# Start-up reordered: gate rows loaded in two parts, the W1 high half split on the Vector engine, first group's attention chain rescheduled

A Trainium2 kernel in raw Bass, reviewed for correctness before it was run.

## The reference

~~~python
import numpy as np
import jax
import jax.numpy as jnp
def _softmax(x, axis=-1):
    return jax.nn.softmax(x, axis=axis)
def _gelu(x):
    return jax.nn.gelu(x, approximate=True)
def _silu(x):
    return jax.nn.silu(x)
def _sigmoid(x):
    return jax.nn.sigmoid(x)
def _layernorm(x, axis=-1, eps=1e-05):
    m = jnp.mean(x, axis=axis, keepdims=True)
    v = jnp.var(x, axis=axis, keepdims=True)
    return (x - m) / jnp.sqrt(v + eps)
def _scatter_add(tgt, idx, src, axis=0):
    return tgt.at[idx].add(src)
def _segment_sum(src, seg, n):
    return jax.ops.segment_sum(src, seg, n)
kernel_name = 'mk_adaln_d1_jaxref_r8_e93e4c'
def setup_inputs(seed: int=0):
    np.random.seed(seed)
    _w = jnp.asarray
    def _L0_attn_setup():
        import jax, jax.numpy as jnp
        import numpy as np
        B, T, D = (4, 512, 128)
        EPS = 1e-06
        key = jax.random.key(seed)
        ks = jax.random.split(key, 9)
        s = 0.02
        f32 = jnp.float32
        return {'x_seq': jax.random.normal(ks[0], (B, T, D), f32), 'W_q': jax.random.normal(ks[1], (D, D), f32) * s, 'b_q': jax.random.normal(ks[2], (D,), f32) * s, 'W_k': jax.random.normal(ks[3], (D, D), f32) * s, 'b_k': jax.random.normal(ks[4], (D,), f32) * s, 'W_v': jax.random.normal(ks[5], (D, D), f32) * s, 'b_v': jax.random.normal(ks[6], (D,), f32) * s, 'W_a': jax.random.normal(ks[7], (D, D), f32) * s, 'b_a': jax.random.normal(ks[8], (D,), f32) * s}
    _L0_attn_in = _L0_attn_setup()
    def _L0_ffn_setup():
        import jax, jax.numpy as jnp
        import numpy as np
        B, S, D, H, E, K = (4, 128, 128, 256, 8, 2)
        key = jax.random.key(seed)
        ks = jax.random.split(key, 5)
        s = 0.02
        return {'x': jax.random.normal(ks[0], (B, S, D), jnp.float32), 'W1': jax.random.normal(ks[1], (E, H, D), jnp.float32) * s, 'b1': jnp.zeros((E, H), jnp.float32), 'W2': jax.random.normal(ks[2], (E, D, H), jnp.float32) * s, 'b2': jnp.zeros((E, D), jnp.float32), 'Wg': jax.random.normal(ks[3], (E, D), jnp.float32) * s, 'bg': jnp.zeros((E,), jnp.float32)}
    _L0_ffn_in = _L0_ffn_setup()
    _L0_c = _w((lambda *s: np.random.randn(*s).astype(np.float32) * 0.05)(16, 128))
    _L0_wmod = _w((lambda *s: np.random.randn(*s).astype(np.float32) * 0.05)(128, 6 * 128) * 128 ** (-0.5))
    _d = {'L0_attn_x_seq': _L0_attn_in['x_seq'], 'L0_attn_W_q': _L0_attn_in['W_q'], 'L0_attn_b_q': _L0_attn_in['b_q'], 'L0_attn_W_k': _L0_attn_in['W_k'], 'L0_attn_b_k': _L0_attn_in['b_k'], 'L0_attn_W_v': _L0_attn_in['W_v'], 'L0_attn_b_v': _L0_attn_in['b_v'], 'L0_attn_W_a': _L0_attn_in['W_a'], 'L0_attn_b_a': _L0_attn_in['b_a'], 'L0_ffn_W1': _L0_ffn_in['W1'], 'L0_ffn_b1': _L0_ffn_in['b1'], 'L0_ffn_W2': _L0_ffn_in['W2'], 'L0_ffn_b2': _L0_ffn_in['b2'], 'L0_ffn_Wg': _L0_ffn_in['Wg'], 'L0_ffn_bg': _L0_ffn_in['bg'], 'L0_c': _L0_c, 'L0_wmod': _L0_wmod}
    _x0 = _d['L0_attn_x_seq']
    _d['L0_attn_x_seq'] = jax.random.normal(jax.random.fold_in(jax.random.key(seed), 1), (16, 256, 128), dtype=_x0.dtype)
    del _x0
    return _d
def reference(L0_attn_x_seq, L0_attn_W_q, L0_attn_b_q, L0_attn_W_k, L0_attn_b_k, L0_attn_W_v, L0_attn_b_v, L0_attn_W_a, L0_attn_b_a, L0_ffn_W1, L0_ffn_b1, L0_ffn_W2, L0_ffn_b2, L0_ffn_Wg, L0_ffn_bg, L0_c, L0_wmod):
    def _L0_attn_ref(x_seq, W_q, b_q, W_k, b_k, W_v, b_v, W_a, b_a):
        import jax, jax.numpy as jnp
        import numpy as np
        B, T, D = (4, 512, 128)
        EPS = 1e-06
        q = jax.nn.relu(x_seq @ W_q.T + b_q)
        k = jax.nn.relu(x_seq @ W_k.T + b_k)
        v = x_seq @ W_v.T + b_v
        A = jax.nn.sigmoid(x_seq @ W_a.T + b_a)
        log_g = jax.lax.cumsum(jnp.log(A + 1e-06), axis=1, reverse=True)
        wk = k * jnp.exp(log_g)
        scores = jnp.einsum('btd,bsd->bts', q, wk)
        Tn = x_seq.shape[1]
        mask = jnp.tril(jnp.ones((Tn, Tn), bool))
        scores = jnp.where(mask, scores, 0.0)
        num = jnp.einsum('bts,bsd->btd', scores, v)
        denom = scores.sum(-1, keepdims=True) + EPS
        return num / denom
    def _L0_ffn_ref(x, W1, b1, W2, b2, Wg, bg):
        import jax, jax.numpy as jnp
        import numpy as np
        B, S, D, H, E, K = (4, 128, 128, 256, 8, 2)
        b, s, d = x.shape
        xt = x.reshape(-1, d)
        gate_logits = xt @ Wg.T + bg
        w, idx = jax.lax.top_k(gate_logits, K)
        w = jax.nn.softmax(w, axis=1)
        h = jax.nn.relu(jnp.einsum('td,ehd->eth', xt, W1) + b1[:, None, :])
        y = jnp.einsum('eth,eoh->eto', h, W2) + b2[:, None, :]
        comb = (jax.nn.one_hot(idx, E, dtype=xt.dtype) * w[..., None]).sum(axis=1)
        out = jnp.einsum('eto,te->to', y, comb)
        return out.reshape(b, s, d)
    x = L0_attn_x_seq
    mod = (_silu(L0_c) @ L0_wmod).reshape(L0_c.shape[0], 6, 1, -1)
    sa, ca, ga, sb, cb, gb = (mod[:, 0], mod[:, 1], mod[:, 2], mod[:, 3], mod[:, 4], mod[:, 5])
    ga = (2 * (ga >= 0) - 1) * jnp.maximum(jnp.abs(ga), 0.25)
    gb = (2 * (gb >= 0) - 1) * jnp.maximum(jnp.abs(gb), 0.25)
    h = _layernorm(x, axis=-1) * (1 + ca) + sa
    x = x + ga * _L0_attn_ref(h, L0_attn_W_q, L0_attn_b_q, L0_attn_W_k, L0_attn_b_k, L0_attn_W_v, L0_attn_b_v, L0_attn_W_a, L0_attn_b_a)
    h = _layernorm(x, axis=-1) * (1 + cb) + sb
    x = x + gb * _L0_ffn_ref(h, L0_ffn_W1, L0_ffn_b1, L0_ffn_W2, L0_ffn_b2, L0_ffn_Wg, L0_ffn_bg)
    return x
_drawn_inputs = setup_inputs
def setup_inputs(seed=0):
    import zlib
    import numpy as np
    out = dict(_drawn_inputs(seed))
    spreads = {'L0_ffn_b1': (0.0, 0.8), 'L0_ffn_b2': (0.0, 0.456), 'L0_ffn_bg': (0.0, 0.717)}
    factors = {'L0_attn_W_q': 8.0,
     'L0_attn_b_q': 48.165,
     'L0_attn_W_k': 8.0,
     'L0_attn_b_k': 60.669,
     'L0_attn_W_v': 6.253,
     'L0_attn_b_v': 8.0,
     'L0_attn_W_a': 8.0,
     'L0_attn_b_a': 8.0,
     'L0_ffn_W1': 7.168,
     'L0_ffn_W2': 5.469,
     'L0_ffn_Wg': 3.318}
    for name, (base, spread) in spreads.items():
        noise = np.random.default_rng([zlib.crc32(name.encode()), seed]).standard_normal(out[name].shape)
        drawn = base * np.exp(spread * noise) if base else spread * noise
        out[name] = jnp.asarray(drawn.astype(out[name].dtype))
    for name, factor in factors.items():
        out[name] = (out[name] * factor).astype(out[name].dtype)
    return out
~~~

## The kernel before

This version passed the check below.

Parts that the change does not touch are left out, as marked.

~~~python
from contextlib import ExitStack
import concourse.bass as bass
from concourse import mybir
F32 = mybir.dt.float32
F32R = mybir.dt.float32r
ALU = mybir.AluOpType
ACT = mybir.ActivationFunctionType
AX = mybir.AxisListType
P = 128
B, S, D = 16, 256, 128
E, H = 8, 256
HB = H // P
T = B * S
TG = 4 * P
G = T // TG
J = TG // P
BG = TG // S
JB = S // P
VW = D + 4
SEQUENCES = [slice(b * S, (b + 1) * S) for b in range(BG)]
COLUMNS = B + 3 + E * HB + E
SC = S + P
LN_EPS = 1e-5
DEN_EPS = 1e-6
LOG_EPS = 1e-6
A_LEAST = -69.0
G_LEAST = 0.25
def adaln_block(nc, x, w_att, columns, rows, w1t, w2t, b2, wmod, out, gate_rows):
    ctx = ExitStack()
    with ctx:
        def sb(name, shape, dt=F32):
            return ctx.enter_context(nc.sbuf_tensor(name, shape, dt))
        def sem(name):
            return ctx.enter_context(nc.semaphore(name))
        x_all = sb("x_all", [P, G * J, D])
        gates = sb("gates", [P, B, 2, D])
        mod = sb("mod", [P, 4, B])
        watt = sb("watt", [P, 4, D])
        watt_hi = sb("watt_hi", [P, 3, D], F32R)
        watt_lo = sb("watt_lo", [P, 3, D], F32R)
        w1 = sb("w1", [P, E * H])
        w1_hi = sb("w1_hi", [P, E * H], F32R)
        w1_lo = sb("w1_lo", [P, E * H], F32R)
        w2 = sb("w2", [P, E, HB, D])
# ... lines 45 to 73 left out
        mv_in = sb("mv_in", [P, J, 2])
        var_in = sb("var_in", [P, J])
        rstd_in = sb("rstd_in", [P, J])
        xn_in = sb("xn_in", [P, J, D])
        x2 = sb("x2", [P, J, D])
# ... lines 79 to 91 left out
        qT = sb("qT", [P, TG])
        kT = sb("kT", [P, TG])
        wkT = sb("wkT", [P, TG])
        v = sb("v", [P, J, VW])
        scores = sb("scores", [P, BG, SC])
        den = sb("den", [P, J])
        rden = sb("rden", [P, J])
        logits = sb("logits", [P, J, E])
        top = sb("top", [P, J, 8])
        gap = sb("gap", [P, J])
        p_gap = sb("p_gap", [P, J])
        p_sum = sb("p_sum", [P, J])
        share1 = sb("share1", [P, J])
        share2 = sb("share2", [P, J])
        larger = sb("larger", [P, J, E, E])
        equal = sb("equal", [P, J, E, E])
        rank = sb("rank", [P, J, E])
        comb1 = sb("comb1", [P, J, E])
        comb2 = sb("comb2", [P, J, E])
        comb = sb("comb", [P, J, E])
        comb_hi = sb("comb_hi", [P, J, E], F32R)
        comb_halves = sb("comb_halves", [P, 2, J, 2, E])
        combT = sb("combT", [P, P], F32R)
        relu = sb("relu", [P, 2, HB, TG])
        acc = sb("acc", [P, J, D])
        scaled = sb("scaled", [P, J, D])
        def bank(name):
            return ctx.enter_context(nc.psum_tensor(name, [P, 512], F32))
        z_ps = [bank("z0"), bank("z1")]
        y_ps = [bank("y0"), bank("y1")]
        bank_a, bank_b, bank_c, bank_d = bank("bank_a"), bank("bank_b"), bank("bank_c"), bank("bank_d")
        def halves_of(ps):
            return [ps[:, b * S:(b + 1) * S] for b in range(BG)]
        FIRST_XN1 = [bank_a[:, 0:S], bank_c[:, 0:S]]
        FIRST_A = [bank_b[:, 0:S], y_ps[1][:, 0:S]]
        FIRST_XN2 = [bank_b[:, 0:S], bank_c[:, 0:S]]
        def needed(g, b, apart):
            return BG * g + (b + 1 if apart else BG)
        in_columns, in_rows, in_wmod, in_x0, in_watt, in_b2, in_w1, in_w2, in_rest = (
            sem(n) for n in ("in_columns", "in_rows", "in_wmod", "in_x0", "in_watt", "in_b2", "in_w1", "in_w2", "in_rest"))
        pool_step, pool_const, b2_zero, v_ones = (sem(n) for n in ("pool_step", "pool_const", "b2_zero", "v_ones"))
        c_exp_done, silu_done, mod_mm, gate_mm, mod_ready, gate_step, g_ready, g_stored, g_loaded = (
            sem(n) for n in ("c_exp_done", "silu_done", "mod_mm", "gate_mm", "mod_ready", "gate_step", "g_ready",
                             "g_stored", "g_loaded"))
        watt_split, w1_high, w1_split, once_step = sem("watt_split"), sem("w1_high"), sem("w1_split"), sem("once_step")
        var1, rstd1, xn1, xn1_T, h1_act, h1_split = (
            sem(n) for n in ("var1", "rstd1", "xn1", "xn1_T", "h1_act", "h1_split"))
        a_mm, k_mm, q_mm, v_mm = sem("a_mm"), sem("k_mm"), sem("q_mm"), sem("v_mm")
        a_clamped, a_exp_done, a_logs, log_g_done, decay_done = (
            sem(n) for n in ("a_clamped", "a_exp_done", "a_logs", "log_g_done", "decay_done"))
        k_done, q_done, v_done, wk_done = sem("k_done"), sem("q_done"), sem("v_done"), sem("wk_done")
        s_mm, s_masked, av_mm = sem("s_mm"), sem("s_masked"), sem("av_mm")
        var2, rstd2, xn2, xn2_T, h2_act, h2_split = (
            sem(n) for n in ("var2", "rstd2", "xn2", "xn2_T", "h2_act", "h2_split"))
        logits_mm, gap_done, gap_exp, comb_done, comb_T, combT_done, b2_mm = (
            sem(n) for n in ("logits_mm", "gap_done", "gap_exp", "comb_done", "comb_T", "combT_done", "b2_mm"))
        z_mm, relu_done, y_mm, acc_step, acc_free, result, stored = (
            sem(n) for n in ("z_mm", "relu_done", "y_mm", "acc_step", "acc_free", "result", "stored"))
        mod_taken, v_gated, x2_kept, norm_step = (sem(n) for n in ("mod_taken", "v_gated", "x2_kept", "norm_step"))
        in_x1, halved, b2_split, last_rows, last_step = (
            sem(n) for n in ("in_x1", "halved", "b2_split", "last_rows", "last_step"))
        att_step, route_step, rank_done, comb1_done = (
            sem(n) for n in ("att_step", "route_step", "rank_done", "comb1_done"))
        B2_AFTER = 5
        ACC_STEPS = E * J + 1
        def acc_steps(e):
            return (e + 1) * J + (e > B2_AFTER)
        x_dram = x.rearrange("(n p) d -> p n d", p=P)
        out_dram = out.rearrange("(n p) d -> p n d", p=P)
        block = ctx.enter_context(nc.Block())
        @block.sync
        def _(sp):
            sp.dma_start(x_all[:, 0:J, :], x_dram[:, 0:J, :]).then_inc(in_x0, 16)
            sp.dma_start(watt[:].rearrange("p m n -> p (m n)"), w_att).then_inc(in_watt, 16)
            sp.dma_start(x_all[:, J:2 * J, :], x_dram[:, J:2 * J, :]).then_inc(in_x1, 16)
            sp.dma_start(w1[:], w1t).then_inc(in_w1, 16)
            sp.dma_start(w2[:].rearrange("p e h n -> p (e h n)"), w2t).then_inc(in_w2, 16)
            sp.dma_start(x_all[:, 2 * J:G * J, :], x_dram[:, 2 * J:G * J, :]).then_inc(in_rest, 16)
            sp.wait_ge(b2_zero, 1)
            for j in range(J):
                for row in (2 * E * j, P // 2 + 2 * E * j):
                    sp.dma_start(b2d[row:row + 2 * E, j, :], b2).then_inc(in_b2, 16)
            sp.wait_ge(g_ready, 1)
            sp.dma_start(gate_rows, g_out[:]).then_inc(g_stored, 16)
            sp.wait_ge(g_stored, 16)
            sp.dma_start(gates[:].rearrange("p b m n -> p (b m n)"),
                         gate_rows.rearrange("b n -> (b n)").partition_broadcast(P)).then_inc(g_loaded, 16)
            with sp.Fori(0, G - 1) as g:
                sp.wait_ge(result, g + 1)
                sp.dma_start(out_dram[:, bass.ts(g, J), :], x_all[:, bass.ts(g, J), :]).then_inc(stored, 16)
            for b in range(BG):
                rows = slice((G - 1) * J + b * JB, (G - 1) * J + (b + 1) * JB)
                sp.wait_ge(last_rows, b + 1)
                sp.dma_start(out_dram[:, rows, :], x_all[:, rows, :]).then_inc(stored, 16)
            sp.wait_ge(stored, 16 * (G - 1 + BG))
        @block.gpsimd
        def _(pool):
            nc.gpsimd.memset(b2d[:], 0.0).then_inc(b2_zero, 1)
            nc.gpsimd.memset(ident[:], 1.0).then_inc(pool_step, 1)
            nc.gpsimd.memset(causal[:], 1.0).then_inc(pool_step, 1)
            nc.gpsimd.memset(before[:], 1.0).then_inc(pool_step, 1)
            nc.gpsimd.memset(half_power[:], -0.5).then_inc(pool_const, 1)
            nc.gpsimd.memset(log_bias[:], 1.0 + LOG_EPS).then_inc(pool_const, 1)
            nc.gpsimd.memset(v[:], 1.0).then_inc(v_ones, 1)
            nc.gpsimd.memset(scaled[:], 0.0).then_inc(acc_free, 1)
            pool.wait_ge(pool_step, 3)
            nc.gpsimd.affine_select(out=ident[:], in_=ident[:], compare_op=ALU.is_equal, fill=0.0, base=0,
                                    pattern=[[1, P]], channel_multiplier=-1).then_inc(pool_const, 1)
            for first in (0, S):
                nc.gpsimd.affine_select(out=causal[:, first:first + P], in_=causal[:, first:first + P],
                                        compare_op=ALU.is_ge, fill=0.0, base=0,
                                        pattern=[[1, P]], channel_multiplier=-1).then_inc(pool_const, 1)
            nc.gpsimd.affine_select(out=before[:], in_=before[:], compare_op=ALU.is_gt, fill=0.0, base=0,
                                    pattern=[[1, E], [-1, E]], channel_multiplier=0).then_inc(pool_const, 1)
            def rstd_of(g, var, var_ready, parts, power, rstd_done):
                for i in range(parts):
                    tiles = slice(i * J // parts, (i + 1) * J // parts)
                    pool.wait_ge(var_ready, parts * g + i + 1)
                    nc.gpsimd.tensor_tensor(power[:, tiles], var[:, tiles], half_power[:, tiles],
                                            ALU.pow).then_inc(rstd_done, 1)
            def gate_of(g, which):
                return gates[:, bass.ts(g, BG), which, :].unsqueeze(2).to_broadcast([P, BG, JB, D])
            def gate_v(g):
                pool.wait_ge(v_done, g + 1)
                rows = v[:].rearrange("p (b j) d -> p b j d", b=BG)[:, :, :, 0:D]
                nc.gpsimd.tensor_tensor(rows, rows, gate_of(g, 0), ALU.mult).then_inc(v_gated, 1)
            def finish(g):
                pool.wait_ge(x2_kept, g + 1)
                pool.wait_ge(acc_step, ACC_STEPS * (g + 1))
                nc.gpsimd.tensor_tensor(scaled[:].rearrange("p (b j) d -> p b j d", b=BG),
                                        acc[:].rearrange("p (b j) d -> p b j d", b=BG), gate_of(g, 1),
                                        ALU.mult).then_inc(acc_free, 1)
                pool.wait_ge(acc_free, g + 2)
                nc.gpsimd.tensor_tensor(x_all[:, bass.ts(g, J), :], scaled[:], x_all[:, bass.ts(g, J), :],
                                        ALU.add).then_inc(result, 1)
                pool.wait_ge(result, g + 1)
            def experts(g, following, preparing):
                if following:
                    gate_v(g + 1)
                if preparing:
                    rstd_of(g + 2, var_in, var1, 1, rstd_in, rstd1)
                if following:
                    rstd_of(g + 1, var_eps, var2, BG, rstd, rstd2)
                if following:
                    finish(g)
            pool.wait_ge(pool_const, 6)
            rstd_of(0, var_in, var1, 1, rstd_in, rstd1)
            pool.wait_ge(in_w1, 16)
            nc.gpsimd.tensor_copy(w1_hi[:], w1[:]).then_inc(w1_high, 1)
            pool.wait_ge(g_loaded, 16)
            gate_v(0)
            rstd_of(1, var_in, var1, 1, rstd_in, rstd1)
            rstd_of(0, var_eps, var2, BG, rstd, rstd2)
            with pool.Fori(0, G - 2) as g:
                experts(g, True, True)
            experts(G - 2, True, False)
        @block.scalar
        def _(act):
            act.dma_start(column_data[:], columns).then_inc(in_columns, 16)
            act.dma_start(wm[:].rearrange("p m n -> p (m n)"), wmod).then_inc(in_wmod, 16)
            nc.scalar.preload_act_table_set("natural_log_exp_and_others")
            act.dma_start(row_data[:], rows.partition_broadcast(P)).then_inc(in_rows, 16)
            act.wait_ge(in_columns, 16)
            nc.scalar.activation(c_exp[:], c_in, ACT.Exp, scale=-1.0).then_inc(c_exp_done, 1)
            def modulate(g, dst, ready, places, apart, shift, done):
                for b in range(BG):
                    act.wait_ge(ready, needed(g, b, apart))
                    nc.scalar.activation(dst[:, b * S:(b + 1) * S], places[b], ACT.Identity,
                                         scale=mod_now[:, shift + 1, b:b + 1],
                                         bias=mod_now[:, shift, b:b + 1]).then_inc(done, 1)
            def h1_of(g, places, apart=False):
                act.wait_ge(mod_taken, g + 1)
                modulate(g, h1, xn1_T, places, apart, 0, h1_act)
            def a_of(g):
                for b, cols in enumerate(SEQUENCES):
                    act.wait_ge(a_clamped, BG * g + b + 1)
                    nc.scalar.activation(a_exp[:, cols], a_in[:, cols], ACT.Exp, scale=-1.0).then_inc(a_exp_done, 1)
                for b, cols in enumerate(SEQUENCES):
                    act.wait_ge(a_exp_done, BG * g + b + 1)
                    nc.scalar.activation(a_up[:, cols], a_exp[:, cols], ACT.Ln, scale=LOG_EPS,
                                         bias=log_bias[:]).then_inc(a_logs, 1)
                    nc.scalar.activation(a_down[:, cols], a_exp[:, cols], ACT.Ln, scale=1.0, bias=1.0).then_inc(a_logs, 1)
            def k_of(g):
                act.wait_ge(k_mm, g + 1)
                nc.scalar.activation(kT[:], bank_c[:], ACT.Relu, bias=bqka[:, 1:2]).then_inc(k_done, 1)
            def q_of(g):
                act.wait_ge(q_mm, g + 1)
                nc.scalar.activation(qT[:], bank_d[:], ACT.Relu, bias=bqka[:, 0:1]).then_inc(q_done, 1)
            def decay_of(g):
                for b, cols in enumerate(SEQUENCES):
                    act.wait_ge(log_g_done, BG * g + b + 1)
                    nc.scalar.activation(decay[:, cols], log_g[:, cols], ACT.Exp).then_inc(decay_done, 1)
            def h2_of(g, places, apart=False):
                modulate(g, h2, xn2_T, places, apart, 2, h2_act)
                nc.scalar.copy(x_all[:, bass.ts(g, J), :], x2[:]).then_inc(x2_kept, 1)
            def gap_of(g):
                act.wait_ge(gap_done, g + 1)
                nc.scalar.activation(p_gap[:], gap[:], ACT.Exp).then_inc(gap_exp, 1)
            def relu_of(g, e):
                for hb in range(HB):
                    act.wait_ge(z_mm, HB * (E * g + e) + hb + 1)
                    nc.scalar.activation(relu[:, e % 2, hb, :], z_ps[hb][:], ACT.Relu,
                                         bias=b1[:, HB * e + hb:HB * e + hb + 1]).then_inc(relu_done, 1)
            def experts(g, following):
                for e in range(E):
                    relu_of(g, e)
                    if e == 0:
                        gap_of(g)
                        if following:
                            h1_of(g + 1, halves_of(bank_a))
                    if following and e == 2:
                        a_of(g + 1)
                        k_of(g + 1)
                    if following and e == 3:
                        q_of(g + 1)
                        decay_of(g + 1)
                    if following and e == E - 1:
                        h2_of(g + 1, halves_of(bank_b))
            act.wait_ge(pool_const, 6)
            h1_of(0, FIRST_XN1, True)
            a_of(0)
            k_of(0)
            q_of(0)
            decay_of(0)
            h2_of(0, FIRST_XN2, True)
            with act.Fori(0, G - 1) as g:
                experts(g, True)
            experts(G - 1, False)
        ATT_STEPS = 3 * J + 3 * BG
        NORM_STEPS = 2 * J
        ROUTE_STEPS = J + 9
        @block.vector
        def _(dve):
            once = [0]
            def after_once(instruction):
                once[0] += 1
                instruction.then_inc(once_step, 1)
                dve.wait_ge(once_step, once[0])
            att_count, route_count = [0], [0]
            def att_signal(instruction):
                att_count[0] += 1
                instruction.then_inc(att_step, 1)
            def att_wait(g):
                dve.wait_ge(att_step, ATT_STEPS * g + att_count[0])
            def att_hold(g):
                att_wait(g)
                nc.vector.memset(carrier[:], 0.0)
            def route_signal(instruction):
                route_count[0] += 1
                instruction.then_inc(route_step, 1)
            def route_wait(g):
                dve.wait_ge(route_step, ROUTE_STEPS * g + route_count[0])
            def normalise(g, rows, at, mean_var, power, rstd_ready, parts, dst, done):
                for j in range(J):
                    if j % (J // parts) == 0:
                        dve.wait_ge(rstd_ready, parts * g + j * parts // J + 1)
                    nc.vector.tensor_scalar(dst[:, j, :], rows[:, at + j, :], mean_var[:, j, 0:1], power[:, j:j + 1],
                                            ALU.subtract, ALU.mult).then_inc(done, 1)
            def measure_in(g):
                for j in range(J):
                    nc.vector.bn_stats(stats_in[:, j, :], x_all[:, g * J + j, :]).then_inc(norm_step, 1)
                dve.wait_ge(norm_step, NORM_STEPS * g + J)
                nc.vector.memset(carrier[:], 0.0)
                for j in range(J):
                    nc.vector.bn_aggr(mv_in[:, j, :], stats_in[:, j, :]).then_inc(norm_step, 1)
                dve.wait_ge(norm_step, NORM_STEPS * (g + 1))
                nc.vector.tensor_scalar_add(var_in[:], mv_in[:, :, 1], LN_EPS).then_inc(var1, 1)
            def normalise_in(g):
                normalise(g, x_all, g * J, mv_in, rstd_in, rstd1, 1, xn_in, xn1)
            def take_mod(g):
                nc.vector.tensor_copy(mod_now[:], mod[:, :, bass.ts(g, BG)]).then_inc(mod_taken, 1)
            def split_h1(g):
                att_count[0] = 0
                for b, cols in enumerate(SEQUENCES):
# ... lines 366 to 368 left out
                    nc.vector.tensor_tensor(h1_lo[:, cols], h1[:, cols], h1_hi[:, cols].bitcast(F32),
                                            ALU.subtract).then_inc(h1_split, 1)
            def clamp_a(g, places, apart=False):
                for b, cols in enumerate(SEQUENCES):
                    dve.wait_ge(a_mm, needed(g, b, apart))
                    nc.vector.tensor_scalar(a_in[:, cols], places[b], bqka[:, 2:3], A_LEAST, ALU.add,
                                            ALU.max).then_inc(a_clamped, 1)
            def v_of(g):
                dve.wait_ge(v_mm, g + 1)
                nc.vector.tensor_tensor(v[:, :, 0:D], bank_a[:].rearrange("p (j d) -> p j d", j=J),
                                        bv.unsqueeze(1).to_broadcast([P, J, D]), ALU.add).then_inc(v_done, 1)
            def sum_logs(g):
                for b in range(BG):
                    dve.wait_ge(a_logs, 2 * (BG * g + b + 1))
                    back = slice(b * S + S - 1, b * S - 1 if b else None, -1)
                    nc.vector.tensor_tensor_scan(log_g[:, back], a_up[:, back], a_down[:, back], 0.0,
                                                 ALU.add, ALU.subtract).then_inc(log_g_done, 1)
            def decay_k(g):
                dve.wait_ge(k_done, g + 1)
                for b, cols in enumerate(SEQUENCES):
# ... lines 389 to 394 left out
            def add_attention(g):
# ... lines 396 to 398 left out
                for b, ps in enumerate((bank_d, bank_a)):
                    tiles = slice(b * JB, (b + 1) * JB)
                    dve.wait_ge(av_mm, BG * g + b + 1)
                    att_signal(nc.vector.tensor_scalar_add(
# ... lines 403 to 406 left out
                    for j in range(JB):
                        t = b * JB + j
                        att_signal(nc.vector.scalar_tensor_tensor(
                            out=x2[:, t, :], in0=ps[:, j * S:j * S + D], scalar=rden[:, t:t + 1],
                            in1=x_all[:, g * J + t, :], op0=ALU.mult, op1=ALU.add))
                        x2_step.append(att_count[0])
                for b in range(BG):
                    tiles = slice(b * JB, (b + 1) * JB)
                    for j in range(b * JB, (b + 1) * JB):
                        dve.wait_ge(att_step, ATT_STEPS * g + x2_step[j])
# ... lines 417 to 422 left out
                assert att_count[0] == ATT_STEPS, att_count
            def normalise_x2(g):
                normalise(g, x2, 0, mv, rstd, rstd2, BG, xn, xn2)
            def split_h2(g):
# ... lines 427 to 502 left out
            def experts(g, following, preparing):
# ... lines 504 to 509 left out
                if following:
                    clamp_a(g + 1, halves_of(bank_b))
                add_expert(g, 1)
                if following:
# ... lines 514 to 516 left out
                if following:
                    sum_logs(g + 1)
                if preparing:
                    normalise_in(g + 2)
                if following:
                    decay_k(g + 1)
                add_expert(g, 2)
                dve.wait_ge(comb_done, g + 1)
# ... lines 525 to 531 left out
                if following:
                    normalise_x2(g + 1)
                copy_combT(g)
                add_expert(g, 5)
# ... lines 536 to 540 left out
            def finish_last():
                g = G - 1
                dve.wait_ge(x2_kept, G)
                dve.wait_ge(acc_free, G)
                dve.wait_ge(result, G - 1)
                for b in range(BG):
                    rows = slice(b * JB, (b + 1) * JB)
                    both = slice(g * J + b * JB, g * J + (b + 1) * JB)
                    dve.wait_ge(acc_step, ACC_STEPS * g + acc_steps(E - 1) - J + (b + 1) * JB)
                    nc.vector.tensor_tensor(scaled[:, rows, :], acc[:, rows, :],
                                            gates[:, g * BG + b, 1, :].unsqueeze(1).to_broadcast([P, JB, D]),
                                            ALU.mult).then_inc(last_step, 1)
                    dve.wait_ge(last_step, b + 1)
                    nc.vector.tensor_tensor(x_all[:, both, :], scaled[:, rows, :], x_all[:, both, :],
                                            ALU.add).then_inc(last_rows, 1)
            def split_w1_low(i):
                cols = slice(i * E * H // 4, (i + 1) * E * H // 4)
                nc.vector.tensor_tensor(w1_lo[:, cols], w1[:, cols], w1_hi[:, cols].bitcast(F32),
                                        ALU.subtract).then_inc(w1_split, 1)
            dve.wait_ge(in_x0, 16)
            measure_in(0)
            dve.wait_ge(c_exp_done, 1)
            after_once(nc.vector.tensor_scalar_add(c_den[:], c_exp[:], 1.0))
            after_once(nc.vector.reciprocal(c_rec[:], c_den[:]))
            nc.vector.tensor_tensor(c_silu[:], c_in, c_rec[:], ALU.mult).then_inc(silu_done, 1)
            normalise_in(0)
            dve.wait_ge(in_watt, 16)
            after_once(nc.vector.tensor_copy(watt_hi[:], watt[:, 0:3, :]))
            nc.vector.tensor_tensor(watt_lo[:], watt[:, 0:3, :], watt_hi[:].bitcast(F32),
                                    ALU.subtract).then_inc(watt_split, 1)
            dve.wait_ge(mod_mm, 1)
            mod_ps = z_ps[0][:, 0:4 * B].rearrange("p (m b) -> p m b", m=4)
            nc.vector.tensor_copy(mod[:, 0:3:2, :], mod_ps[:, 0:3:2, :]).then_inc(mod_ready, 1)
            nc.vector.tensor_scalar_add(mod[:, 1:4:2, :], mod_ps[:, 1:4:2, :], 1.0).then_inc(mod_ready, 1)
            dve.wait_ge(mod_ready, 2)
            take_mod(0)
            dve.wait_ge(gate_mm, 1)
            g_ps = y_ps[0][0:B, 0:2 * D]
            after_once(nc.vector.tensor_copy(g_raw[:], g_ps))
            nc.vector.tensor_scalar(g_sign[:], g_raw[:], 0.0, 2.0, ALU.is_ge, ALU.mult).then_inc(gate_step, 1)
            after_once(nc.vector.scalar_tensor_tensor(out=g_neg[:], in0=g_raw[:], scalar=-1.0, in1=g_raw[:],
                                                      op0=ALU.mult, op1=ALU.max))
            after_once(nc.vector.tensor_scalar_max(g_mag[:], g_neg[:], G_LEAST))
            dve.wait_ge(gate_step, 1)
            nc.vector.scalar_tensor_tensor(out=g_out[:], in0=g_sign[:], scalar=-1.0, in1=g_mag[:],
                                           op0=ALU.add, op1=ALU.mult).then_inc(g_ready, 1)
            split_h1(0)
            dve.wait_ge(in_x1, 16)
            measure_in(1)
            clamp_a(0, FIRST_A, True)
            dve.wait_ge(in_rows, 16)
            dve.wait_ge(v_ones, 1)
            v_of(0)
            sum_logs(0)
            dve.wait_ge(w1_high, 1)
            split_w1_low(0)
            decay_k(0)
            split_w1_low(1)
            split_w1_low(2)
            dve.wait_ge(pool_const, 6)
            mask_scores(0)
            normalise_in(1)
            add_attention(0)
            split_w1_low(3)
            normalise_x2(0)
            dve.wait_ge(in_b2, 16 * 2 * J)
            after_once(nc.vector.tensor_copy(b2_halves[:], b2d[:]))
            split_h2(0)
            nc.vector.tensor_tensor(b2_halves[P // 2:], b2d[P // 2:], b2_halves[P // 2:].bitcast(F32),
                                    ALU.subtract).then_inc(b2_split, 1)
            dve.wait_ge(in_rest, 16)
            with dve.Fori(0, G - 2) as g:
                experts(g, True, True)
            experts(G - 2, True, False)
            experts(G - 1, False, False)
            finish_last()
        @block.tensor
        def _(pe):
            def mm(dst, lhsT, rhs, start=True, stop=True):
                return nc.tensor.matmul(dst, lhsT, rhs, start=start, stop=stop)
            def in_halves(dst, w_hi, w_lo, m_hi, m_lo):
                mm(dst, w_hi, m_hi, stop=False)
                mm(dst, w_hi, m_lo, start=False, stop=False)
                return mm(dst, w_lo, m_hi, start=False)
            def transpose_rows(g, rows, ready, places, done):
                for b in range(BG):
                    pe.wait_ge(ready, J * g + (b + 1) * JB)
                    for j in range(JB):
                        last = nc.tensor.transpose(places[b][:, j * P:(j + 1) * P], rows[:, b * JB + j, :], ident[:])
                    last.then_inc(done, 1)
            def a_and_k(g, places):
                for b in range(BG):
                    cols = slice(b * S, (b + 1) * S)
                    pe.wait_ge(h1_split, BG * g + b + 1)
                    in_halves(places[b], watt_hi[:, 2, :], watt_lo[:, 2, :], h1_hi[:, cols], h1_lo[:, cols]).then_inc(a_mm, 1)
                in_halves(bank_c[:], watt_hi[:, 1, :], watt_lo[:, 1, :], h1_hi[:], h1_lo[:]).then_inc(k_mm, 1)
            def v_of(g):
                for j in range(J):
                    last = mm(bank_a[:, j * D:(j + 1) * D], h1[:, j * P:(j + 1) * P], watt[:, 3, :])
                last.then_inc(v_mm, 1)
            def q_of(g):
                in_halves(bank_d[:], watt_hi[:, 0, :], watt_lo[:, 0, :], h1_hi[:], h1_lo[:]).then_inc(q_mm, 1)
            def scores_of(g):
                pe.wait_ge(q_done, g + 1)
                for b, ps in enumerate((bank_b, bank_c)):
                    t0 = b * S
                    pe.wait_ge(wk_done, BG * g + b + 1)
                    mm(ps[:, 0:S], wkT[:, t0:t0 + P], qT[:, t0:t0 + S])
                    mm(ps[:, S:SC], wkT[:, t0 + P:t0 + S], qT[:, t0 + P:t0 + S]).then_inc(s_mm, 1)
# ... lines 650 to 671 left out
            def hidden(g, e):
                for hb in range(HB):
                    if e > 0:
                        pe.wait_ge(relu_done, HB * (E * g + e - 1) + hb + 1)
                    w = slice((HB * e + hb) * P, (HB * e + hb + 1) * P)
                    in_halves(z_ps[hb][:], w1_hi[:, w], w1_lo[:, w], h2_hi[:], h2_lo[:]).then_inc(z_mm, 1)
            def expert_out(g, e):
                pe.wait_ge(relu_done, HB * (E * g + e) + HB)
# ... lines 680 to 688 left out
            def experts(g, following):
                hidden(g, 0)
                if following:
                    transpose_rows(g + 1, xn_in, xn1, halves_of(bank_a), xn1_T)
                hidden(g, 1)
                expert_out(g, 0)
                hidden(g, 2)
                if following:
                    a_and_k(g + 1, halves_of(bank_b))
                expert_out(g, 1)
                hidden(g, 3)
                if following:
                    v_of(g + 1)
                    q_of(g + 1)
                expert_out(g, 2)
                hidden(g, 4)
                expert_out(g, 3)
                if following:
                    scores_of(g + 1)
                hidden(g, 5)
                if following:
                    values_of(g + 1)
                expert_out(g, 4)
                hidden(g, 6)
                transpose_comb(g)
                expert_out(g, 5)
                hidden(g, 7)
                b2_of(g)
                if following:
                    transpose_rows(g + 1, xn, xn2, halves_of(bank_b), xn2_T)
                expert_out(g, 6)
                expert_out(g, 7)
                if following:
                    logits_of(g + 1)
                    pe.wait_ge(h2_split, 2 * BG * (g + 2))
            pe.wait_ge(in_wmod, 16)
            pe.wait_ge(silu_done, 1)
            for i, chunk in enumerate((0, 1, 3, 4)):
                last = mm(z_ps[0][:, i * B:(i + 1) * B], wm[:, chunk, :], c_silu[:])
            last.then_inc(mod_mm, 1)
            for i, chunk in enumerate((2, 5)):
                last = mm(y_ps[0][0:B, i * D:(i + 1) * D], c_silu[:], wm[:, chunk, :])
            last.then_inc(gate_mm, 1)
            pe.wait_ge(pool_const, 6)
            transpose_rows(0, xn_in, xn1, FIRST_XN1, xn1_T)
            pe.wait_ge(watt_split, 1)
            a_and_k(0, FIRST_A)
            v_of(0)
            q_of(0)
            scores_of(0)
            values_of(0)
            transpose_rows(0, xn, xn2, FIRST_XN2, xn2_T)
            pe.wait_ge(in_columns, 16)
            logits_of(0)
            pe.wait_ge(h2_split, 2 * BG)
            pe.wait_ge(w1_split, 4)
            pe.wait_ge(in_w2, 16)
            pe.wait_ge(b2_split, 1)
            with pe.Fori(0, G - 1) as g:
                experts(g, True)
            experts(G - 1, False)
def kernel(**inputs):
    import numpy as np
    import concourse.bacc as bacc
    from concourse.bass_utils import run_bass_kernel_spmd
    def a(name):
        return np.asarray(inputs["L0_" + name])
    arrays = {
        "x": a("attn_x_seq").reshape(T, D),
        "w_att": np.concatenate([a(f"attn_W_{m}").T for m in "qkav"], axis=1),
        "columns": np.concatenate([a("c").T, np.stack([a(f"attn_b_{m}") for m in "qka"], axis=1),
                                   a("ffn_b1").reshape(E * HB, P).T, a("ffn_Wg").T], axis=1),
        "rows": np.concatenate([a("attn_b_v"), a("ffn_bg")]),
        "w1t": a("ffn_W1").transpose(2, 0, 1).reshape(D, E * H),
        "w2t": a("ffn_W2").reshape(E, D, HB, P).transpose(3, 0, 2, 1).reshape(P, E * HB * D),
        "b2": np.concatenate([a("ffn_b2")] * 2),
        "wmod": a("wmod"),
    }
    arrays = {name: np.ascontiguousarray(value) for name, value in arrays.items()}
    nc = bacc.Bacc("TRN2", target_bir_lowering=False, num_devices=1)
    args = {name: nc.dram_tensor(f"{name}_dram", value.shape, F32, kind="ExternalInput").ap()
            for name, value in arrays.items()}
    out = nc.dram_tensor("out_dram", (T, D), F32, kind="ExternalOutput").ap()
    gate_rows = nc.dram_tensor("gate_rows", (B, 2 * D), F32, kind="Internal").ap()
    adaln_block(nc, out=out, gate_rows=gate_rows, **args)
    got = run_bass_kernel_spmd(nc, [{f"{name}_dram": value for name, value in arrays.items()}], core_ids=[0])
    return got.results[0]["out_dram"].reshape(B, S, D)
~~~

## The change

The change shortens the prologue before the expert loop. The broadcast of the gate rows is split so that the two sequences of group 0 arrive first, and the bulk load of the remaining `x` rows is queued behind that small part. The rounding of W1 to its high half moves from GpSimd to the Vector engine, and the low-half pieces fill gaps in the attention chain. Q and the decay are brought forward on the Tensor and Scalar engines so that the first scores start sooner.

~~~diff
--- before.py
+++ after.py
@@ -132,9 +132,9 @@
         pool_step, pool_const, b2_zero, v_ones = (sem(n) for n in ("pool_step", "pool_const", "b2_zero", "v_ones"))
         c_exp_done, silu_done, mod_mm, gate_mm, mod_ready, gate_step, g_ready, g_stored, g_loaded = (
             sem(n) for n in ("c_exp_done", "silu_done", "mod_mm", "gate_mm", "mod_ready", "gate_step", "g_ready",
                              "g_stored", "g_loaded"))
-        watt_split, w1_high, w1_split, once_step = sem("watt_split"), sem("w1_high"), sem("w1_split"), sem("once_step")
+        watt_split, w1_split, once_step = sem("watt_split"), sem("w1_split"), sem("once_step")
         var1, rstd1, xn1, xn1_T, h1_act, h1_split = (
             sem(n) for n in ("var1", "rstd1", "xn1", "xn1_T", "h1_act", "h1_split"))
         a_mm, k_mm, q_mm, v_mm = sem("a_mm"), sem("k_mm"), sem("q_mm"), sem("v_mm")
         a_clamped, a_exp_done, a_logs, log_g_done, decay_done = (
@@ -165,18 +165,20 @@
             sp.dma_start(watt[:].rearrange("p m n -> p (m n)"), w_att).then_inc(in_watt, 16)
             sp.dma_start(x_all[:, J:2 * J, :], x_dram[:, J:2 * J, :]).then_inc(in_x1, 16)
             sp.dma_start(w1[:], w1t).then_inc(in_w1, 16)
             sp.dma_start(w2[:].rearrange("p e h n -> p (e h n)"), w2t).then_inc(in_w2, 16)
-            sp.dma_start(x_all[:, 2 * J:G * J, :], x_dram[:, 2 * J:G * J, :]).then_inc(in_rest, 16)
             sp.wait_ge(b2_zero, 1)
             for j in range(J):
                 for row in (2 * E * j, P // 2 + 2 * E * j):
                     sp.dma_start(b2d[row:row + 2 * E, j, :], b2).then_inc(in_b2, 16)
             sp.wait_ge(g_ready, 1)
             sp.dma_start(gate_rows, g_out[:]).then_inc(g_stored, 16)
             sp.wait_ge(g_stored, 16)
-            sp.dma_start(gates[:].rearrange("p b m n -> p (b m n)"),
-                         gate_rows.rearrange("b n -> (b n)").partition_broadcast(P)).then_inc(g_loaded, 16)
+            for some in (slice(0, BG), slice(BG, B)):
+                sp.dma_start(gates[:, some].rearrange("p b m n -> p (b m n)"),
+                             gate_rows[some, :].rearrange("b n -> (b n)").partition_broadcast(P)).then_inc(g_loaded, 16)
+                if some.start == 0:
+                    sp.dma_start(x_all[:, 2 * J:G * J, :], x_dram[:, 2 * J:G * J, :]).then_inc(in_rest, 16)
             with sp.Fori(0, G - 1) as g:
                 sp.wait_ge(result, g + 1)
                 sp.dma_start(out_dram[:, bass.ts(g, J), :], x_all[:, bass.ts(g, J), :]).then_inc(stored, 16)
             for b in range(BG):
@@ -235,14 +237,13 @@
                 if following:
                     finish(g)
             pool.wait_ge(pool_const, 6)
             rstd_of(0, var_in, var1, 1, rstd_in, rstd1)
-            pool.wait_ge(in_w1, 16)
-            nc.gpsimd.tensor_copy(w1_hi[:], w1[:]).then_inc(w1_high, 1)
+            rstd_of(1, var_in, var1, 1, rstd_in, rstd1)
             pool.wait_ge(g_loaded, 16)
             gate_v(0)
-            rstd_of(1, var_in, var1, 1, rstd_in, rstd1)
             rstd_of(0, var_eps, var2, BG, rstd, rstd2)
+            pool.wait_ge(g_loaded, 2 * 16)
             with pool.Fori(0, G - 2) as g:
                 experts(g, True, True)
             experts(G - 2, True, False)
         @block.scalar
@@ -310,10 +311,10 @@
             act.wait_ge(pool_const, 6)
             h1_of(0, FIRST_XN1, True)
             a_of(0)
             k_of(0)
+            decay_of(0)
             q_of(0)
-            decay_of(0)
             h2_of(0, FIRST_XN2, True)
             with act.Fori(0, G - 1) as g:
                 experts(g, True)
             experts(G - 1, False)
@@ -584,26 +585,27 @@
             dve.wait_ge(gate_step, 1)
             nc.vector.scalar_tensor_tensor(out=g_out[:], in0=g_sign[:], scalar=-1.0, in1=g_mag[:],
                                            op0=ALU.add, op1=ALU.mult).then_inc(g_ready, 1)
             split_h1(0)
+            clamp_a(0, FIRST_A, True)
             dve.wait_ge(in_x1, 16)
             measure_in(1)
-            clamp_a(0, FIRST_A, True)
+            sum_logs(0)
             dve.wait_ge(in_rows, 16)
             dve.wait_ge(v_ones, 1)
+            normalise_in(1)
+            decay_k(0)
             v_of(0)
-            sum_logs(0)
-            dve.wait_ge(w1_high, 1)
-            split_w1_low(0)
-            decay_k(0)
-            split_w1_low(1)
-            split_w1_low(2)
+            dve.wait_ge(in_w1, 16)
+            after_once(nc.vector.tensor_copy(w1_hi[:], w1[:]))
             dve.wait_ge(pool_const, 6)
             mask_scores(0)
-            normalise_in(1)
+            split_w1_low(0)
+            split_w1_low(1)
             add_attention(0)
+            split_w1_low(2)
+            normalise_x2(0)
             split_w1_low(3)
-            normalise_x2(0)
             dve.wait_ge(in_b2, 16 * 2 * J)
             after_once(nc.vector.tensor_copy(b2_halves[:], b2d[:]))
             split_h2(0)
             nc.vector.tensor_tensor(b2_halves[P // 2:], b2d[P // 2:], b2_halves[P // 2:].bitcast(F32),
@@ -732,10 +734,10 @@
             pe.wait_ge(pool_const, 6)
             transpose_rows(0, xn_in, xn1, FIRST_XN1, xn1_T)
             pe.wait_ge(watt_split, 1)
             a_and_k(0, FIRST_A)
+            q_of(0)
             v_of(0)
-            q_of(0)
             scores_of(0)
             values_of(0)
             transpose_rows(0, xn, xn2, FIRST_XN2, xn2_T)
             pe.wait_ge(in_columns, 16)
~~~

## The check

The check is the build for the chip, then a run in the instruction-level simulator with its race detector on. The run must end, and the outputs must be finite and agree with the reference within bounds. The ways it can end:

A. it passes
B. a data race: two accesses to the same memory (SBUF, PSUM or DRAM) that nothing orders, a PSUM bank conflict among them
C. a semaphore race: a wait that different increments can meet, or an increment or clear that is not ordered with a wait and can change what the wait sees
D. deadlock or hang: instructions wait on each other for ever, whether the build finds the cycle, the simulator stops, or the run times out
E. NaN or inf turns up in an output or on the way
F. wrong values: finite, but they differ from the reference by more than the check allows
G. a read of memory that was never written or still holds another tile's data, or an access out of bounds
H. the build refuses the kernel: no space, an operand or instruction that the hardware rules do not allow, or a check of the builder such as low-precision accumulation
I. the chip stops the program with an error

## The review, before the run

**Gate load, `gates` and `g_loaded`.** SP now issues two DMAs that both end in `.then_inc(g_loaded, 16)`. The first fills `gates[:, 0:2]` and the second fills `gates[:, 2:16]`. Between them SP issues only the `x_all` load on `in_rest`, and it waits on nothing, so both gate DMAs can be in flight together.

GpSimd does `pool.wait_ge(g_loaded, 16)` and then `gate_v(0)`, which reads `gates[:, 0:2, 0, :]`. The semaphore can reach 32. The value 16 can come from the first DMA alone, from the second alone, or from a mixture such as 10 + 6. The Trainium skill's page "DMA: Bandwidth & Descriptors" says that each participating engine posts its own increment. It adds that completion is not FIFO per issuing engine, and that two in-flight DMAs on one semaphore can satisfy the earlier wait too soon. Issuing both from SP is therefore no ordering.

The later `pool.wait_ge(g_loaded, 2 * 16)` is a full total and is sound for the loop. The intermediate 16 is not. Other DMA semaphores are waited on only at their totals: `in_b2` at `16 * 2 * J`, `stored` at `16 * (G - 1 + BG)`, and separate `in_x0`, `in_x1`, `in_rest`. This wait deserves the least trust.

**`w1_hi`.** Vector waits `in_w1` 16, copies, and `after_once` waits for the copy before any `split_w1_low`. PE reads both halves after `w1_split` 4, which follows on the same engine. `once_step` counts match, because the counter advances with each call. The f32r copy has the same form as the existing `watt_hi` copy. Safe.

**`rstd_in`, `var_in`, `mv_in`.** `rstd_of(1, ...)` now comes before the gate wait. It waits `var1` 2, from `measure_in(1)`. That follows `split_h1(0)`, whose inputs need all of `normalise_in(0)` and the transposes. No old value is still being read.

**`xn_in`.** `normalise_in(1)` moves earlier, but it follows `sum_logs(0)`. Its chain runs through `a_logs`, `a_clamped` and `a_mm` back to PE work issued after the group 0 transposes. Safe.

**PSUM.**
- `bank_d` takes Q before V; nothing used it earlier, and `scores_of` waits `q_done` before `values_of` can write it.
- `bank_a` takes V after `h1_split` 2, hence after Scalar read the transposed rows.
- `bank_b` is rewritten by the scores after `wk_done`, which comes after `clamp_a`.
- `bank_c` is rewritten after `k_done`, through `wk_done`.
- `values_of` is not shown in full; its waits are unchanged by the edit.

**Deadlock.**
- Vector's `normalise_in(1)` needs `rstd1` 2, and GpSimd gives that before `gate_v(0)`, which itself needs the later `v_done`. The order is consistent.
- Scalar runs `k_of`, `decay_of`, `q_of`. Vector's `decay_k` needs only the first two, and PE needs `q_done` only for the scores.
- The `in_rest` load now sits behind `g_ready` and `g_stored`. Vector raises `g_ready` well before its own wait on `in_rest`, so no cycle forms.

**Shapes and bounds.** `gates[:, some]` covers 2 and 14 sequences, and `gate_rows[some, :]` has 512 and 3584 elements. Both flatten contiguously and match per partition. The two destinations are disjoint.

**Later readers of `gates`.** The loop's `gate_of` follows the wait for 32. `finish_last` on Vector waits for `result`, which GpSimd raises after that wait.

**Numerics.** No formula changes, and `v_ones` and `in_rows` are still awaited before `v_of(0)`.

The remaining doubt is whether the detector treats DMAs of one queue as ordered, in which case this passes. It might also report the gate read itself as a data race rather than the ambiguous wait.

Chances: A 17%, B 7%, C 70%, D 2%, E 0.5%, F 1.5%, G 1%, H 0.5%, I 0.5%.

Forecast: C

## The result

The version failed with a semaphore race.

~~~text
SemaphoreRace: Pool (I-121) waits for semaphore $121 g_loaded >= 16, which can be met by SP (I-69) (incremented it to 16) and also by SP (I-71) (incremented it to 32): on hardware the wait may pass after either.
~~~

## The repair

A later version passed the same check. Against the failing version:

~~~diff
--- before.py
+++ after.py
@@ -127,18 +127,19 @@
         FIRST_XN2 = [bank_b[:, 0:S], bank_c[:, 0:S]]
         def needed(g, b, apart):
             return BG * g + (b + 1 if apart else BG)
         in_columns, in_rows, in_wmod, in_x0, in_watt, in_b2, in_w1, in_w2, in_rest = (
             sem(n) for n in ("in_columns", "in_rows", "in_wmod", "in_x0", "in_watt", "in_b2", "in_w1", "in_w2", "in_rest"))
         pool_step, pool_const, b2_zero, v_ones = (sem(n) for n in ("pool_step", "pool_const", "b2_zero", "v_ones"))
         c_exp_done, silu_done, mod_mm, gate_mm, mod_ready, gate_step, g_ready, g_stored, g_loaded = (
             sem(n) for n in ("c_exp_done", "silu_done", "mod_mm", "gate_mm", "mod_ready", "gate_step", "g_ready",
                              "g_stored", "g_loaded"))
+        g0_loaded = sem("g0_loaded")
         watt_split, w1_split, once_step = sem("watt_split"), sem("w1_split"), sem("once_step")
         var1, rstd1, xn1, xn1_T, h1_act, h1_split = (
             sem(n) for n in ("var1", "rstd1", "xn1", "xn1_T", "h1_act", "h1_split"))
         a_mm, k_mm, q_mm, v_mm = sem("a_mm"), sem("k_mm"), sem("q_mm"), sem("v_mm")
         a_clamped, a_exp_done, a_logs, log_g_done, decay_done = (
             sem(n) for n in ("a_clamped", "a_exp_done", "a_logs", "log_g_done", "decay_done"))
         k_done, q_done, v_done, wk_done = sem("k_done"), sem("q_done"), sem("v_done"), sem("wk_done")
         s_mm, s_masked, av_mm = sem("s_mm"), sem("s_masked"), sem("av_mm")
         var2, rstd2, xn2, xn2_T, h2_act, h2_split = (
@@ -167,21 +168,21 @@
             sp.dma_start(w1[:], w1t).then_inc(in_w1, 16)
             sp.dma_start(w2[:].rearrange("p e h n -> p (e h n)"), w2t).then_inc(in_w2, 16)
             sp.wait_ge(b2_zero, 1)
             for j in range(J):
                 for row in (2 * E * j, P // 2 + 2 * E * j):
                     sp.dma_start(b2d[row:row + 2 * E, j, :], b2).then_inc(in_b2, 16)
             sp.wait_ge(g_ready, 1)
             sp.dma_start(gate_rows, g_out[:]).then_inc(g_stored, 16)
             sp.wait_ge(g_stored, 16)
-            for some in (slice(0, BG), slice(BG, B)):
+            for some, loaded in ((slice(0, BG), g0_loaded), (slice(BG, B), g_loaded)):
                 sp.dma_start(gates[:, some].rearrange("p b m n -> p (b m n)"),
-                             gate_rows[some, :].rearrange("b n -> (b n)").partition_broadcast(P)).then_inc(g_loaded, 16)
+                             gate_rows[some, :].rearrange("b n -> (b n)").partition_broadcast(P)).then_inc(loaded, 16)
                 if some.start == 0:
                     sp.dma_start(x_all[:, 2 * J:G * J, :], x_dram[:, 2 * J:G * J, :]).then_inc(in_rest, 16)
             with sp.Fori(0, G - 1) as g:
                 sp.wait_ge(result, g + 1)
                 sp.dma_start(out_dram[:, bass.ts(g, J), :], x_all[:, bass.ts(g, J), :]).then_inc(stored, 16)
             for b in range(BG):
                 rows = slice((G - 1) * J + b * JB, (G - 1) * J + (b + 1) * JB)
                 sp.wait_ge(last_rows, b + 1)
                 sp.dma_start(out_dram[:, rows, :], x_all[:, rows, :]).then_inc(stored, 16)
@@ -233,22 +234,22 @@
                 if preparing:
                     rstd_of(g + 2, var_in, var1, 1, rstd_in, rstd1)
                 if following:
                     rstd_of(g + 1, var_eps, var2, BG, rstd, rstd2)
                 if following:
                     finish(g)
             pool.wait_ge(pool_const, 6)
             rstd_of(0, var_in, var1, 1, rstd_in, rstd1)
             rstd_of(1, var_in, var1, 1, rstd_in, rstd1)
-            pool.wait_ge(g_loaded, 16)
+            pool.wait_ge(g0_loaded, 16)
             gate_v(0)
             rstd_of(0, var_eps, var2, BG, rstd, rstd2)
-            pool.wait_ge(g_loaded, 2 * 16)
+            pool.wait_ge(g_loaded, 16)
             with pool.Fori(0, G - 2) as g:
                 experts(g, True, True)
             experts(G - 2, True, False)
         @block.scalar
         def _(act):
             act.dma_start(column_data[:], columns).then_inc(in_columns, 16)
             act.dma_start(wm[:].rearrange("p m n -> p (m n)"), wmod).then_inc(in_wmod, 16)
             nc.scalar.preload_act_table_set("natural_log_exp_and_others")
             act.dma_start(row_data[:], rows.partition_broadcast(P)).then_inc(in_rows, 16)
~~~

## Which parts matter

Each of these was run through the same check:

- only the part of the repair at lines 136 to 136 (from `watt_split, w1_split, once_step = sem("watt_split"), sem("w1_split"), `) of the failing version: failed with a semaphore race, as before
- the repair without its part at lines 176 to 178 (from `for some in (slice(0, BG), slice(BG, B)):`) of the failing version: deadlocked ("DeadlockException: Deadlock detected! / simulate(): machine quiescent with 20 timeline(s) still parked — deadlock: /   core 0 I-121: parked on SemWait { wait: SyncWait { sync_type: semaphore, id: 122, ant_name: Some("g0_loaded"), wait_mode: sem_ge_imm, wait_value: Some(16), wait_reg: None }, receive_overhead_ns: 8 }")
- the repair without its part at lines 242 to 245 (from `pool.wait_ge(g_loaded, 16)`) of the failing version: deadlocked ("DeadlockException: Deadlock detected! / simulate(): machine quiescent with 26 timeline(s) still parked — deadlock: /   core 0 I-129: parked on SemWait { wait: SyncWait { sync_type: semaphore, id: 121, ant_name: Some("g_loaded"), wait_mode: sem_ge_imm, wait_value: Some(32), wait_reg: None }, receive_overhead_ns: 8 }")

## Why

SP issues the gate load in two pieces from one loop, `for some in (slice(0, BG), slice(BG, B)):`. Both pieces end in `.then_inc(g_loaded, 16)`. Between them SP issues only the `x_all` load on `in_rest`, and it waits for nothing. The two gate DMAs can therefore be in flight together, and `g_loaded` can reach 32.

GpSimd then runs `pool.wait_ge(g_loaded, 16)` and `gate_v(0)`, which reads the gate rows of sequences 0 and 1. The wait is meant to say that the first piece has landed. What it tests is only that 16 increments have arrived, out of 32 that nothing orders against the wait. Before the change one DMA gave all 16, so the same wait was a wait for the total.

The tool's message fits this line by line. Pool I-121 is the only wait for `g_loaded >= 16`. SP I-69 and I-71 are the two gate DMAs, and their spacing agrees with the one `in_rest` load issued between them. In the simulated run the first took the semaphore to 16 and the second to 32. The checker objects because either can meet the wait. The later `pool.wait_ge(g_loaded, 2 * 16)` asks for the whole total and is not named.

The repair gives the first piece its own semaphore. SP's loop pairs `slice(0, BG)` with `g0_loaded` and `slice(BG, B)` with `g_loaded`. Pool waits `g0_loaded` 16 before `gate_v(0)` and `g_loaded` 16 before its loop. Each semaphore is now raised by one DMA only, so 16 is its total and means that exactly that DMA has landed. This cures the ambiguity rather than hiding it. No wait is dropped, and the early start of `gate_v(0)` stays.

The runs of parts show that the edits belong together:
- The run named only by line 136, beside which the repair adds `g0_loaded = sem("g0_loaded")`, still failed with the semaphore race. The declaration alone changes nothing.
- Without the SP part, both DMAs still raise `g_loaded` and nothing raises `g0_loaded`. The two gate DMAs need nothing from this Pool wait and can complete, but Pool's wait for `g0_loaded` 16, ahead of `gate_v(0)`, has no instruction that could meet it. Pool parks there.
- Without the Pool part, SP raises `g0_loaded` and `g_loaded` by 16 each. Pool's first wait for `g_loaded` 16 passes on the second piece. Its later wait for 32, just before its loop, cannot be met, because no further instruction raises `g_loaded`. Pool parks there.

The rest of the change is left as it is by the repair, and the repaired version passes. The W1 split on Vector, the earlier `normalise_in(1)`, Q before V, the earlier decay and the later `in_rest` load therefore have nothing to do with this failure.

Waiting for 32 before `gate_v(0)`, or letting SP wait for the first piece before issuing the second, should also remove the ambiguity. Both give up some overlap, and both are not run.

The evidence does not show that the simulated GpSimd ever read a gate row too early. It also does not settle whether the race detector would have reported the read of `gates` had the semaphore check not spoken first.

## On a chip

It could do harm: the Trainium skill's page "DMA: Bandwidth & Descriptors" says the increments are posted per engine and reports stale partitions on trn2 when two in-flight DMAs shared one semaphore. Here `gate_v(0)` would then scale `v` of group 0 by gate rows that have not arrived on some partitions, giving wrong output without an error. How often is not shown; by the code the first piece is 256 KiB and the second queues behind a 1.5 MiB load, so the window may be narrow.

## The review in hindsight

The forecast was right. The deciding step was to set the total of 32 against the intermediate wait for 16 and to note that SP waits on nothing between the two DMAs. Listing the other DMA semaphores, all waited on only at their totals, showed that this was the one new pattern in the file.

One clause goes further than its support: "The value 16 can come from the first DMA alone, from the second alone, or from a mixture such as 10 + 6." The cited page says that an engine's semaphore write lands only after every earlier write from that engine. If both DMAs use all 16 engines from one queue, the second piece cannot supply 16 by itself while the first is missing. The mixture is the case the page supports on a chip: some engines have posted for both pieces while others have posted for neither. The number of engines used was not worked out. The checker's verdict does not depend on it, since it treats either DMA's increment as able to meet the wait.

## What to carry to other kernels

When one DMA is split into several, look again at every wait on its semaphore. While the pieces can be in flight together, a value below the new total no longer says which piece has landed, even when one engine issues them all. Give each piece that is awaited separately its own semaphore, or wait only for the total. Change the increments and the waits together: here, leaving either side of the repair out ended in a deadlock.
